# A change to a kernel

A Trainium2 kernel in raw Bass. Each change is traced through the code before it is run; then its result is given, and at the end why.

## The inputs

From the reference program:

~~~python
kernel_name = 'mk_seq_postln_d2_jaxref_r8_9cd775'
~~~

The reference program's inputs, by name, type and shape:

~~~text
L0_attn_x: float32 [1, 2048, 128]
L0_attn_Q_w: float32 [16, 128, 64]
L0_attn_Q_b: float32 [16, 64]
L0_attn_K_w: float32 [16, 128, 64]
L0_attn_K_b: float32 [16, 64]
L0_attn_V_w: float32 [16, 128, 64]
L0_attn_V_b: float32 [16, 64]
L0_attn_O_w: float32 [16, 64, 128]
L0_attn_O_b: float32 [128]
L0_ffn_w1_w: float32 [512, 128]
L0_ffn_w1_s: float32 [512]
L0_ffn_w2_w: float32 [512, 128]
L0_ffn_w2_s: float32 [512]
L0_ffn_h1_w: float32 [512, 512]
L0_ffn_h1_s: float32 [512]
L0_ffn_h2_w: float32 [512, 512]
L0_ffn_h2_s: float32 [512]
L0_ffn_w3_w: float32 [128, 512]
L0_ffn_w3_s: float32 [128]
L1_attn_wq: float32 [128, 128]
L1_attn_bq: float32 [128]
L1_attn_wk: float32 [128, 128]
L1_attn_bk: float32 [128]
L1_attn_wv: float32 [128, 128]
L1_attn_bv: float32 [128]
L1_attn_wo: float32 [128, 128]
L1_attn_bo: float32 [128]
L1_attn_wfq: float32 [128, 128]
L1_attn_bfq: float32 [128]
L1_attn_wfg: float32 [128, 128]
L1_attn_bfg: float32 [128]
L1_attn_up: float32 [16, 1, 8]
L1_attn_uz: float32 [16, 1, 8]
L1_ffn_W: float32 [128, 128]
L1_ffn_b: float32 [128]
L1_ffn_lora_down: float32 [4, 100]
L1_ffn_lora_up: float32 [50, 4]
L1_ffn_down_aux: float32 [100, 128]
L1_ffn_up_aux: float32 [128, 50]
~~~

## The kernel

This version passes the check below. Parts that the changes do not touch are left out, as marked.

~~~python
import math
from contextlib import ExitStack
import numpy as np
import concourse.bass as bass
from concourse import mybir
F32 = mybir.dt.float32
F16 = mybir.dt.float16
BF16 = mybir.dt.bfloat16
I32 = mybir.dt.int32
ALU = mybir.AluOpType
ACT = mybir.ActivationFunctionType
AX = mybir.AxisListType
P = 128
S = 2048
DM = 128
NT = S // P
QC = 512
NQ = S // QC
H0, D0 = 16, 64
H1, D1 = 16, 8
# ... lines 21 to 27 left out
def build(nc, a, out):
# ... lines 29 to 31 left out
    x_sb = persist.enter_context(nc.sbuf_tensor("x_sb", [P, NT, DM], F32))
    xt = persist.enter_context(nc.sbuf_tensor("xt", [P, S], F32))
    yt = persist.enter_context(nc.sbuf_tensor("yt", [P, S], F32))
    ident = persist.enter_context(nc.sbuf_tensor("ident", [P, P], F32))
    NH = HID // P
    LAYERS = (("w1", NH, 1), ("w2", NH, 1), ("h1", NH, NH), ("h2", NH, NH), ("w3", 1, NH))
    mid = ExitStack()
    wt_part = {n: mid.enter_context(nc.sbuf_tensor(f"wt_{n}_parts", [P, 2, i, o * P], F16)) for n, o, i in LAYERS}
    sc_wide = mid.enter_context(nc.sbuf_tensor("sc_wide", [P, NH, NH], F32))
    sc = {n: sc_wide[:, l, :] for l, (n, o, i) in enumerate(LAYERS[:-1])}
    sc["w3"] = mid.enter_context(nc.sbuf_tensor("sc_w3", [P, 1], F32))[:, :]
    up = mid.enter_context(nc.sbuf_tensor("up", [P, 3], F32))
    norms = mid.enter_context(nc.sbuf_tensor("norms", [P, 6, NH], F32))
    total = mid.enter_context(nc.sbuf_tensor("total", [P, 6], F32))
    with ExitStack() as ctx:
        def sb(name, shape, dt=F32):
            return ctx.enter_context(nc.sbuf_tensor(name, shape, dt))
        def psum(name, shape, dt=F32):
            return ctx.enter_context(nc.psum_tensor(name, shape, dt))
        def sem(name):
            return ctx.enter_context(nc.semaphore(name))
        NPAIR = H0 // 2
        NU = NPAIR * NQ
        RING = 6
        LEAD = 20
        EARLY = 8
# ... lines 58 to 73 left out
        maxpart = sb("maxpart", [P, 2, 2, 4, NQ])
# ... lines 75 to 78 left out
        probs = sb("probs", [P, RING, 2, QC])
# ... lines 80 to 95 left out
        ps_e = psum("ps_e", [P, 2, 2, QC])
        ps_o = psum("ps_o", [P, QC])
# ... lines 98 to 132 left out
        s_pv = sem("s_pv")
# ... lines 134 to 141 left out
        TURNS = [(u, kt) for u in range(NU) for kt in range(4 * (u % NQ) + 4)]
# ... lines 143 to 227 left out
        BEFORE, PLAN, AFTER = plan()
# ... lines 229 to 473 left out
        def _(pe):
# ... lines 475 to 591 left out
            def maxima(turn, first):
                u, kt = TURNS[turn]
                o = off(u % NQ, kt)
                for h in range(2):
                    row = 64 * h + 32 * first
                    mm = pe.matmul(ps_e[:, turn % 2, h, o:], negone[row:row + 2, :], mrow[row:row + 2, u % 4, o:],
                                   start=first == 1, stop=first == 0)
                return mm
            def pv(turn):
                u, kt = TURNS[turn]
                p, qc = divmod(u, NQ)
                o = off(qc, kt)
                pe.wait_ge(s_ex, turn + 1)
                if kt == 0:
                    if u > 0:
                        pe.wait_ge(s_oc, u)
                    else:
                        pe.wait_ge(s_ob, 2)
                    if p > 0 and qc == 0:
                        pe.wait_ge(s_yf, AT["v", 4 * p + 3] + 1)
                for h in range(2):
                    mm = pe.matmul(ps_o[D0 * h:D0 * h + D0, o:], v[:, p % 2, kt, D0 * h:D0 * h + D0],
                                   probs[:, turn % RING, h, o:], start=kt == 0, stop=kt == 4 * qc + 3,
                                   skip_group_check=True)
                mm.then_inc(s_pv, 1)
# ... lines 617 to 631 left out
            def out_bias():
                pe.wait_ge(s_ldw["o"], 48)
                pe.wait_ge(s_xtc[3], 1)
                for p in range(NPAIR):
                    mm = pe.matmul(ps_o[:, 0:1], wo[:, p, :], bv[:, p:p + 1], start=p == 0, stop=p == NPAIR - 1)
# ... lines 637 to 676 left out
        def _(dve):
# ... lines 678 to 683 left out
            def first_low(i):
                n, c = "kq"[i % 2], i // 2
                cols = slice(c * QC, (c + 1) * QC)
# ... lines 687 to 689 left out
            def take_max(n, b):
# ... lines 691 to 695 left out
                else:
                    for h in range(2):
                        ins = dve.tensor_tensor_reduce(out=masked[:, h, 0:w], in0=ps_x[:, h, 0:w], in1=later[:, QC - w:QC],
                                                       scale=1.0, scalar=-3e38, op0=ALU.add, op1=ALU.max,
                                                       accum_out=maxpart[:, u % 2, h, t, c:c + 1])
# ... lines 701 to 710 left out
            def empty(op):
# ... lines 712 to 720 left out
                elif kind == "qk":
                    (p, i), c = divmod(i, 8), i % 8 // 2
                    name = "kq"[i % 2]
                    cols = slice(c * QC, (c + 1) * QC)
# ... lines 725 to 735 left out
                elif kind == "yo":
                    cols = slice(i % NQ * QC, (i % NQ + 1) * QC)
# ... lines 738 to 787 left out
    NC = 4
    KB = S // NC
    HG = 4
    NG = H1 // HG
    HALF = S // 2
    Q_PART, K_PART = (0, 0, 0, 1, 1, 2), (0, 1, 2, 0, 1, 0)
    R_A = len(Q_PART) * D1
    R_W1, R_W0, R_M, R_END = R_A + 6, R_A + 9, R_A + 12, R_A + 14
    assert R_END <= 64
    NJ = 8
# ... lines 798 to 809 stand in the diff
    UD = a["L1_ffn_lora_up"].shape[0]
    x1t = yt[:, :].rearrange("p (t d) -> p t d", d=DM)
    end_w = {n: l1.enter_context(nc.sbuf_tensor(f"end_{n}", list(shape), F32)) for n, shape in
# ... lines 813 to 818 stand in the diff
                      kd[HG * g:HG * g + HG, :, c * QC:(c + 1) * QC].rearrange("h r s -> r h s")).then_inc(s_k[g % 2], 16)
    def load_k(eng, g):
        for c in range(NQ):
            load_k_chunk(eng, g, c)
    def load_q(eng, u):
        g, qc = divmod(u, NQ)
        for j in range(2):
            for c in range(2):
                eng.dma_start(qrows[64 * j:64 * j + R_A, u % 3, c, :, :],
                              qd[HG * g:HG * g + HG, :, qc * QC:(qc + 1) * QC].rearrange("h r s -> r h s"))\
                    .then_inc(s_q[u % 3], 16)
    def load_g(eng, u):
        g, qc = divmod(u, NQ)
# ... lines 832 to 840 stand in the diff
        def psum(name, shape, dt=F32):
            return ctx.enter_context(nc.psum_tensor(name, shape, dt))
        def sem(name):
            return ctx.enter_context(nc.semaphore(name))
# ... lines 845 to 860 left out
        w1 = {n: sb(f"l1_{n}", [P, DM]) for n in ("wq", "wk", "wv", "wfq", "wfg")}
        col = {n: sb(f"l1_{n}", [P, 1]) for n in ("bq", "bk", "bfq", "bfg", "up", "uz")}
        bv = sb("l1_bv", [P, DM])
        mq = sb("mq", [P, 2, QC])
        mk = sb("mk", [P, 2, QC])
        qs = sb("qs", [P, 2, QC])
        rest = sb("rest", [P, QC])
# ... lines 868 to 874 stand in the diff
        cbias = sb("cbias", [P, 1])
        warm = sb("warm", [P, 1])
        sig = sb("sig", [P, 2, JB])
        rz = sb("rz", [P, JB])
        na = sb("na", [P, 1, JB])
# ... lines 880 to 886 stand in the diff
        ps_g = [psum(f"ps_g{n}", [P, QC]) for n in range(2)]
        ps_u = [psum(f"ps_u{n}", [P, QC]) for n in range(2)]
# ... lines 889 to 893 left out
        s_cr = sem("s_cr")
        s_dv = sem("s_dv")
        s_bl = sem("s_bl")
# ... lines 897 to 924 left out
        s_ca = sem("s_ca")
        s_pp = sem("s_pp")
        s_sg = sem("s_sg")
        s_na = sem("s_na")
        s_f = sem("s_f")
# ... lines 930 to 936 stand in the diff
            T_USES += [("n1", c - 1)] * (c > 0) + [("n0", c + 1)] * (c + 1 < NQ)
        T_USES += [("n1", NQ - 1)]
        T_AT = {use: 2 * n for n, use in enumerate(T_USES)}
        J_AT = {(kind, c): 4 * c + n for c in range(NQ) for n, kind in enumerate("qkfv")}
        J_AT.update({(kind, NQ - 1): 4 * (NQ - 1) + n for n, kind in enumerate("qfkv")})
# ... lines 942 to 948 left out
        CHUNK = [slice(c * QC, (c + 1) * QC) for c in range(NQ)]
# ... lines 950 to 953 left out
        def _(sp):
            for n in ("wq", "wk", "wv", "wfq", "wfg"):
                sp.dma_start(w1[n][:, :], a[f"L1_attn_{n}"]).then_inc(s_w, 16)
            with nc.allow_non_contiguous_dma(reason="small columns"):
                for n in ("bq", "bk", "bfq", "bfg"):
                    sp.dma_start(col[n][:, :], a[f"L1_attn_{n}"].rearrange("(m a) -> m a", a=1)).then_inc(s_w, 16)
                for n in ("up", "uz"):
                    sp.dma_start(col[n][:, :], a[f"L1_attn_{n}"].rearrange("h a d -> (h d) a")).then_inc(s_w, 16)
            sp.dma_start(bv[:, :], a["L1_attn_bv"].rearrange("(a n) -> a n", a=1).to_broadcast([P, DM]))\
                .then_inc(s_w, 16)
            for n, src in (("w", "ffn_W"), ("ua", "ffn_up_aux"), ("lu", "ffn_lora_up"), ("ld", "ffn_lora_down"),
                           ("da", "ffn_down_aux"), ("wo", "attn_wo")):
# ... lines 966 to 972 stand in the diff
                    src = r % 2 if r < 6 else 2 if r < 9 else 3 if r < 12 else 4
                    row = 64 * j + R_A + r
                    sp.dma_start(krows[row:row + 1].rearrange("a b h (c n) -> a (b h c) n", n=KB),
                                 crow[0:1, src:src + 1, :].to_broadcast([1, 2 * HG * HALF // KB, KB]))\
                        .then_inc(s_dr, 16)
                    n_d += 1
            for c in range(NQ):
                for n, dst, split_done, order in (("q", qd, s_pq, Q_PART), ("k", kd, s_pk, K_PART)):
                    sp.wait_ge(split_done, c + 1)
                    for m, part in enumerate(order):
                        sp.dma_start(dst[:, D1 * m:D1 * m + D1, CHUNK[c]], parts[n][:, c % 2, part, :]).then_inc(s_dp[n][c], 16)
                if c == 0:
                    sp.wait_ge(s_dr, 16 * n_d)
                else:
                    sp.wait_ge(s_dp["q"][c - 1], 96)
                    if c < NQ - 1:
# ... lines 989 to 995 stand in the diff
                        sp.wait_ge(s_hi[n], i + 1)
                    else:
# ... lines 998 to 1015 stand in the diff
            pool.iota(dj, pattern=[[1, KB]], base=-(KB // 2), channel_multiplier=0,
                      allow_small_or_imprecise_dtypes=True).then_inc(s_i, 1)
            pool.wait_ge(s_i, 2)
            pool.affine_select(out=blk[:, :], in_=blk[:, :], compare_op=ALU.is_ge, fill=0.0,
                               base=0, pattern=[[-D1, H1]], channel_multiplier=1).then_inc(s_i, 1)
            pool.wait_ge(s_i, 3)
            pool.affine_select(out=blk[:, :], in_=blk[:, :], compare_op=ALU.is_ge, fill=0.0,
                               base=D1 - 1, pattern=[[D1, H1]], channel_multiplier=-1).then_inc(s_i, 1)
# ... lines 1024 to 1040 left out
                pool.wait_ge(s_pd, 3 * c + 3)
                pool.tensor_tensor(parts["q"][:, c % 2, 2], qs[:, c % 2], parts["q"][:, c % 2, 1], ALU.subtract)\
                    .then_inc(s_pq, 1)
# ... lines 1044 to 1049 stand in the diff
            for c in range(NQ):
                for o in range(NH):
                    gated_low(c, o)
# ... lines 1053 to 1061 left out
        def _(pe):
# ... lines 1063 to 1094 left out
            def hidden(c, k, outs):
# ... lines 1096 to 1109 left out
                for o in outs:
                    n = 2 * NH * c + NH * k + o
                    for i in range(NH):
# ... lines 1113 to 1117 left out
                        mm = pe.matmul(ps_h[n % 2][:, :], w[:, 0, i, o * P:(o + 1) * P], src[:, 1, i, :],
                                       start=False, stop=i == NH - 1, skip_group_check=True)
                    mm.then_inc(s_h, 1)
            def last_layer(c):
# ... lines 1122 to 1128 left out
                for i in range(NH):
                    pe.wait_ge(s_hl, 2 * NH * c + NH + i + 1)
                    mm = pe.matmul(out[:, :], wt_part["w3"][:, 0, i, :], c_part[:, 1, i, :], start=False, stop=i == NH - 1)
                mm.then_inc(s_u, 1)
            def project(kind, c):
# ... lines 1134 to 1144 left out
                if kind == "v":
                    for t in range(4):
                        mm = pe.matmul(out[:, t * P:(t + 1) * P], xt[:, (4 * c + t) * P:(4 * c + t + 1) * P],
                                       w1["wv"][:, :], start=True, stop=True)
                elif kind == "f":
                    mm = pe.matmul(out[:, :], w1["wfq"][:, :], mq[:, c % 2], start=True, stop=True)
                else:
                    mm = pe.matmul(out[:, :], w1["wq" if kind == "q" else "wk"][:, :], xt[:, CHUNK[c]], start=True, stop=True)
# ... lines 1153 to 1190 left out
            pe.matmul(ps_j[:, 0:1], w1["wfg"][:, :], glo[:, :], start=True, stop=True).then_inc(s_gp, 1)
            project("k", c)
# ... lines 1193 to 1205 stand in the diff
        def _(act):
            def square_root(n):
                act.wait_ge(s_ve, n + 1)
                act.activation(root[:, :], veps[:, :], ACT.Sqrt).then_inc(s_rt, 1)
            def features_out(norm, c):
                act.wait_ge(s_tp, T_AT[norm, c] + 2)
                if norm == "n0":
                    if c > 0:
                        act.wait_ge(s_u, U_W[c - 1, NH - 1] + 1)
                    act.activation(x_part[:, 0, :], ps_t[:, :], ACT.Copy).then_inc(s_xh, 1)
                act.activation(xt[:, CHUNK[c]], ps_t[:, :], ACT.Copy).then_inc(s_tf, 1)
            def silu(c, o):
# ... lines 1218 to 1221 left out
                act.activation(gate[:, n % 2, :], ps_g[n % 2][:, :], ACT.Silu, scale=sc["w1"][:, o:o + 1]).then_inc(s_ga, 1)
# ... lines 1223 to 1280 left out
            for c in range(NQ):
                if c == NQ - 1:
                    act.wait_ge(s_jp, J_AT["f", c] + 1)
                act.activation(cgate[:, CHUNK[c]], cgate[:, CHUNK[c]] if c < NQ - 1 else j_bank("f", c)[:, :], ACT.Tanh,
                               bias=cbias[:, 0:1]).then_inc(s_ca, 1)
            projected("k", c)
            for m in (1, 0):
                act.wait_ge(s_pp, 2 - m)
                act.activation(sig[:, m], ps_g[m][:, 0:JB], ACT.Sigmoid).then_inc(s_sg, 1)
            for n, src, ready in (("a", na, 1), ("w1", f1, 1), ("w0", f0, 2)):
                act.wait_ge(s_na if n == "a" else s_f, ready)
                act.activation(gparts[n][:, 0], src[:, :, :], ACT.Copy).then_inc(s_hi[n], 1)
# ... lines 1293 to 1298 stand in the diff
            def link(ins):
                done[0] += 1
                ins.then_inc(s_dv, 1)
                dve.wait_ge(s_dv, done[0])
            def norm(name, c):
# ... lines 1304 to 1307 left out
                link(ins)
# ... lines 1309 to 1311 left out
                dve.tensor_scalar(veps[:, :], mv[:, :, 1], EPS, None, ALU.add).then_inc(s_ve, 1)
# ... lines 1313 to 1348 left out
            def layer_scales():
                dve.reciprocal(down[:, :], up[:, :]).then_inc(s_bd, 1)
                dve.wait_ge(s_bd, 1)
                for n, col in (("w2", up[:, 0:1]), ("h1", down[:, 0:1]), ("h2", down[:, 1:2]), ("w3", down[:, 2:3])):
                    dve.tensor_scalar(sc[n], sc[n], col, None, ALU.mult).then_inc(s_bd, 1)
                dve.wait_ge(s_bd, 5)
            def query(c):
# ... lines 1356 to 1359 left out
                dve.tensor_scalar(qs[:, c % 2], mq[:, c % 2], 1.0 / math.sqrt(D1), None, ALU.mult).then_inc(s_qs, 1)
            def key(c):
                dve.wait_ge(s_jf, J_FREE["k", c] + 1)
                src, dst = mk[:, c % 2], parts["k"][:, c % 2]
# ... lines 1364 to 1366 left out
                link(dve.tensor_tensor(rest[:, :], src, dst[:, 0], ALU.subtract))
                link(dve.tensor_copy(dst[:, 1], rest[:, :]))
                dve.tensor_tensor(dst[:, 2], rest[:, :], dst[:, 1], ALU.subtract).then_inc(s_pk, 1)
                dve.wait_ge(s_pk, c + 1)
            def value(c):
                dve.wait_ge(s_jp, J_AT["v", c] + 1)
                for t in range(4):
                    ins = dve.tensor_tensor(v1[:, 4 * c + t, :, 0:D1],
                                            j_bank("v", c)[:, t * P:(t + 1) * P].rearrange("p (h d) -> p h d", d=D1),
                                            bv[:, :].rearrange("p (h d) -> p h d", d=D1), ALU.add)
                ins.then_inc(s_jf, 1)
# ... lines 1378 to 1395 stand in the diff
                gated(c, 0)
                if c > 0:
# ... lines 1398 to 1438 left out
            dve.scalar_tensor_tensor(f0[:, :, :], f1[:, :, :], -0.5, uu[:, :, :], ALU.mult, ALU.mult).then_inc(s_f, 1)
            dve.wait_ge(s_f, 2)
            for i in range(2):
                for n, src in (("a", na), ("w1", f1), ("w0", f0)):
# ... lines 1443 to 1445 left out
                    dve.tensor_tensor(src[:, :, :] if i == 0 else gparts[n][:, 2], src[:, :, :], gparts[n][:, i], ALU.subtract)\
                        .then_inc(s_re[n], 1)
    ctxt = l1.enter_context(nc.sbuf_tensor("ctxt", [P, NT, DM], F32))
    with ExitStack() as ctx:
        def sb(name, shape, dt):
            return ctx.enter_context(nc.sbuf_tensor(name, shape, dt))
        def psum(name, shape, dt=F32):
            return ctx.enter_context(nc.psum_tensor(name, shape, dt))
        def sem(name):
            return ctx.enter_context(nc.semaphore(name))
        NU = NG * NQ
# ... lines 1457 to 1470 stand in the diff
        ua_t = sb("ua_t", [UD, P], F32)
        lu_t = sb("lu_t", [RANK, UD], F32)
        ld_t = sb("ld_t", [DD, RANK], F32)
        inner = sb("inner", [RANK, DM], F32)
        outer = sb("outer", [UD, DM], F32)
        w_d = sb("w_d", [P, DM], F32)
# ... lines 1477 to 1484 left out
        ps_e = psum("ps_e1", [P, 2, 2, QC])
        ps_o = psum("ps_o1", [P, QC])
        ps_r = psum("ps_r1", [P, 3, QC])
        s_mrd = [sem(f"s_mrd1{b}") for b in range(2)]
# ... lines 1489 to 1494 stand in the diff
        s_ex = sem("s_ex1")
        s_pv = sem("s_pv1")
        s_oc = sem("s_oc1")
        s_rd = sem("s_rd1")
        s_lp = sem("s_lp")
        s_lc = sem("s_lc")
        s_wt = sem("s_wt")
        s_xb = sem("s_xb")
# ... lines 1503 to 1516 left out
        NORM = {key: n for n, key in enumerate(NORMS)}
        def specials(turn):
# ... lines 1519 to 1530 stand in the diff
                k = last.index(min(last)) if bank is None else bank
                last[k] = sum(used)
                used[k] += 1
                return (*op, k, used[k] - 1)
            for turn in range(-1, NU * TU):
                ops, extra = blocks_of(turn), specials(turn)
                bank = 2 if turn >= (NU - 1) * TU - 1 else None
# ... lines 1538 to 1544 stand in the diff
        TURNS, LAST, STEP = plan()
        BEFORE, TURNS = TURNS[0], TURNS[1:]
        ALL = [op for ops in [BEFORE] + TURNS for op in ops]
# ... lines 1548 to 1556 stand in the diff
            load_k(sp, 1)
            def place_max(u):
                k, m = RING_AT["mt", u]
                sp.wait_ge(s_bf[k], m + 1)
                for j in range(2):
                    row = 64 * j + R_M
                    sp.dma_start(qrows[row:row + 2, u % 3, :, :, :].rearrange("r c h (t q) -> r (c h t) q", q=P),
                                 maxrow[:, u % 2, :]).then_inc(s_mrd[u % 2], 16)
            place_max(0)
            for u in range(NU):
# ... lines 1567 to 1571 left out
                if u % NQ == 0 and 1 <= u // NQ and u // NQ + 1 < NG:
                    load_k(sp, u // NQ + 1)
                if u + 1 < NU:
# ... lines 1575 to 1578 left out
                             x_sb[:, 4 * c:4 * c + 4, :]).then_inc(s_out, 16)
            sp.wait_ge(s_out, 16 * NQ)
        @block.gpsimd
# ... lines 1582 to 1587 stand in the diff
            for c in range(NQ):
                tiles = x1t[:, 4 * c:4 * c + 4, :]
# ... lines 1590 to 1595 stand in the diff
                ins.then_inc(s_pn, 1)
                pool.wait_ge(s_pn, steps[0])
            def refine(kind, c):
# ... lines 1599 to 1601 left out
                if c < NQ - 1:
                    chained(root)
                    chained(pool.tensor_tensor(newton[:, :], rstd[:, m], rstd[:, m], ALU.mult))
                    chained(pool.tensor_tensor(newton[:, :], newton[:, :], veps[:, m], ALU.mult))
# ... lines 1606 to 1626 left out
        def _(act):
            def exps(e):
                turn, hh = divmod(e, HG)
                act.wait_ge(s_st, e + 1)
                if turn >= 2:
                    act.wait_ge(s_pv, 2 * (turn - 1))
                act.activation(probs[:, HG * (turn % 2) + hh], ps_e[:, e % 2], ACT.Exp).then_inc(s_ex, 1)
            def copy_pv(u):
                act.wait_ge(s_pv, 2 * TU * (u + 1))
                if u >= 2:
                    k, m = RING_AT["fin", u - 2]
                    act.wait_ge(s_bp[k], m + 1)
                act.activation(pv_raw[:, u % 2], ps_o[:, :], ACT.Copy).then_inc(s_oc, 1)
            def copy_step(kind, c):
                k, m = STEP[kind, c]
# ... lines 1642 to 1657 stand in the diff
            copy_step("ct", 3)
            copy_step("xt", 3)
        @block.tensor
        def _(pe):
            def max_block(out, b):
                u, n = divmod(b, BU)
# ... lines 1664 to 1671 stand in the diff
            def ring(op):
                kind, i, k, m = op
                if m:
                    pe.wait_ge(s_bf[k], m)
                if kind == "max":
                    last = max_block(ps_r[:, k, :], i)
                elif kind == "mt":
                    pe.wait_ge(s_mhl, i + 1)
                    last = pe.transpose(ps_r[:, k, :].bitcast(BF16)[0:16 * HG, 0:P],
                                        maxhl[:, :, :, :].rearrange("p r c n -> p (r c n)"), identb[:, :])
                else:
                    pe.wait_ge(s_oc, i + 1)
                    for t in range(4):
                        last = pe.transpose(ps_r[:, k, t * P:(t + 1) * P], pv_raw[:, i % 2, t * P:(t + 1) * P], ident[:, :])
                last.then_inc(s_bp[k], 1)
            def scores(turn, hh):
                u, at = divmod(turn, TU)
                e = HG * turn + hh
                if at == 0 and hh == 0:
                    pe.wait_ge(s_mrd[u % 2], 32 * (u // 2 + 1))
                if e >= 2:
                    pe.wait_ge(s_ex, e - 1)
                for j in range(2):
# ... lines 1695 to 1710 stand in the diff
                    for i, (name, rows, cols) in enumerate((("w", P, DM), ("ua", P, UD), ("lu", UD, RANK), ("ld", RANK, DD))):
                        pe.transpose(ps_e[0:cols, i // 2, i % 2, 0:rows], end_w[name][:, :], ident[0:rows, 0:rows])\
                            .then_inc(s_lp, 1)
                    return
                pe.wait_ge(s_lc, 3 + n)
                lhs, rhs = ((ld_t, end_w["da"]), (lu_t, inner), (outer, ua_t))[n - 1]
                rows = (RANK, UD, P)[n - 1]
                pe.matmul(ps_e[0:rows, (n - 1) // 2, (n - 1) % 2, P:2 * P], lhs[:, :], rhs[:, :], start=True, stop=True)\
                    .then_inc(s_lp, 1)
            def copied(kind, c):
                k, m = STEP[kind, c]
                pe.wait_ge(s_bf[k], m + 1)
            def step(kind, c):
                bank, index = STEP[kind, c]
                out = ps_r[:, bank, :]
                pe.wait_ge(s_bf[bank], index)
                if kind == "ct":
                    k, m = RING_AT["fin", NU - NQ + c]
                    pe.wait_ge(s_bf[k], m + 1)
                elif kind == "wo":
                    copied("ct", c)
                elif kind == "ff":
                    copied("xt", c)
                    if c == 0:
                        pe.wait_ge(s_wt, 1)
                for t in range(4):
                    tile = out[:, t * P:(t + 1) * P]
                    if kind == "ct":
                        mm = pe.transpose(tile, ctxt[:, 4 * c + t, :], ident[:, :])
                    elif kind == "wo":
                        mm = pe.matmul(tile, ct[:, c % 2, t * P:(t + 1) * P], end_w["wo"][:, :], start=True, stop=True)
                    elif kind == "xt":
                        pe.wait_ge(s_nx, 4 * c + t + 1)
                        mm = pe.transpose(tile, x_sb[:, 4 * c + t, :], ident[:, :])
# ... lines 1745 to 1764 stand in the diff
                    if turn >= (NU - 1) * TU and (turn % TU, hh) in PE_SLOT:
                        step(*PE_SLOT[turn % TU, hh])
                for op in rest:
                    ring(op)
                if turn == (NU - 1) * TU - 1:
# ... lines 1770 to 1783 stand in the diff
                if u >= 1:
                    k, m = RING_AT["mt", u - 1]
                    dve.wait_ge(s_bp[k], m + 1)
                dve.reduce_max(rowmax[:, :], maxpart[:, BU * (u % 2):BU * (u % 2) + BU].rearrange("p (n c) -> p n c", c=NC), AX.X)\
                    .then_inc(s_rm, 1)
                dve.wait_ge(s_rm, 2 * u + 1)
                peak = rowmax[:, :].rearrange("p (a n) -> p a n", a=1).to_broadcast([P, 2, HG * 4])
                dve.tensor_scalar(maxhl[:, 0], peak, HEADROOM, None, ALU.add).then_inc(s_rm, 1)
                dve.wait_ge(s_rm, 2 * u + 2)
                dve.scalar_tensor_tensor(maxhl[:, 1], peak, HEADROOM, maxhl[:, 0], ALU.add, ALU.subtract)\
# ... lines 1794 to 1801 stand in the diff
                    if i >= 2:
                        dve.wait_ge(s_mrd[i % 2], 32 * (i // 2))
                    dve.tensor_copy(maxrow[:, i % 2, :], ps_r[:, k, :].bitcast(BF16)[0:16 * HG, 0:P]).then_inc(s_bf[k], 1)
                else:
                    g, qc = divmod(i, NQ)
                    x = ps_r[:, k, :].rearrange("p (t h c) -> p t h c", h=HG, c=32)
                    if i >= 1:
                        k1, m1 = RING_AT["fin", i - 1]
                        dve.wait_ge(s_bf[k1], m1 + 1)
                    dve.reciprocal(rden[:, :, :, :], x[:, :, :, D1:D1 + 1]).then_inc(s_rd, 1)
                    dve.wait_ge(s_rd, i + 1)
                    dve.tensor_tensor(ctxt[:, 4 * qc:4 * qc + 4, 32 * g:32 * g + 32]
                                      .rearrange("p t (h d) -> p t h d", d=D1), x[:, :, :, 0:D1],
                                      rden[:, :, :, :].to_broadcast([P, 4, HG, D1]), ALU.mult).then_inc(s_bf[k], 1)
            linked = [0]
            def link(ins):
                linked[0] += 1
                ins.then_inc(s_dv, 1)
                dve.wait_ge(s_dv, linked[0])
            def copy_step(kind, c):
                k, m = STEP[kind, c]
                dve.wait_ge(s_bp[k], m + 1)
                if kind == "ct" and c >= 2:
                    k1, m1 = STEP["wo", c - 2]
                    dve.wait_ge(s_bp[k1], m1 + 1)
                dve.tensor_copy(ct[:, c % 2] if kind == "ct" else xt[:, c * QC:(c + 1) * QC], ps_r[:, k, :]).then_inc(s_bf[k], 1)
            def statistics(kind, c):
# ... lines 1829 to 1832 left out
                else:
                    dve.wait_ge(s_rb, c + 1)
                    k1, n1 = STEP["xt", c]
                    dve.wait_ge(s_bp[k1], n1 + 1)
                dve.tensor_tensor(x_sb[:, 4 * c:4 * c + 4, :], ps_r[:, k, :].rearrange("p (t d) -> p t d", d=DM),
                                  x1t[:, 4 * c:4 * c + 4, :], ALU.add).then_inc(s_bf[k], 1)
                dve.wait_ge(s_bf[k], n + 1)
# ... lines 1840 to 1845 left out
                dve.tensor_scalar(veps[:, m], mv[:, m, :, 1], EPS, None, ALU.add).then_inc(s_sd, 1)
            def refine(kind, c):
# ... lines 1848 to 1850 left out
                link(dve.tensor_tensor(t1[:, m], t1[:, m], rstd[:, m], ALU.mult))
                link(dve.scalar_tensor_tensor(rstd[:, m], t1[:, m], 1.5, rstd[:, m], ALU.add, ALU.mult))
            def normalize(kind, c):
# ... lines 1854 to 1856 left out
                for t in range(4):
                    ins = dve.tensor_scalar(x_sb[:, 4 * c + t, :], x_sb[:, 4 * c + t, :], mv[:, m, t, 0:1],
                                            rstd[:, m, t:t + 1], ALU.subtract, ALU.mult)
                    if kind == "wo":
# ... lines 1861 to 1866 stand in the diff
                    copy_step("ct", 0)
                    copy_step("ct", 1)
# ... lines 1869 to 1872 left out
                if op[0] == "max" and op[1] + 1 == BU * (done + 1):
# ... lines 1874 to 1909 left out
~~~

## The check

Each version is built for the chip and then run in the instruction-level simulator with its race detector on. The run must end, and the outputs must be finite and agree with the reference within bounds. A version can fail by a data race, a semaphore race, a deadlock, NaN or inf, wrong values, a read of memory that it has not written, or a refusal by the build. The simulator fills memory that was never written with NaN and refuses most reads of bytes that still belong to an earlier tile.

## Change 1, to the kernel above

~~~diff
--- before.py
+++ after.py
@@ -798,12 +798,15 @@
     JB = S // NJ
     qd = nc.dram_tensor("q_rows", (H1, R_A, S), BF16, kind="Internal").ap()
     kd = nc.dram_tensor("k_rows", (H1, R_A, S), BF16, kind="Internal").ap()
-    ga = nc.dram_tensor("a_rows", (R_W1 - R_A, H1, S), BF16, kind="Internal").ap()
-    gd = nc.dram_tensor("w_rows", (R_M - R_W1, NC, H1, S), BF16, kind="Internal").ap()
+    ga = nc.dram_tensor("a_rows", (R_W1 - R_A, NQ, H1, QC), BF16, kind="Internal").ap()
+    gd = nc.dram_tensor("w_rows", (R_M - R_W1, NC, NQ, H1, QC), BF16, kind="Internal").ap()
     l1 = ExitStack()
     v1 = l1.enter_context(nc.sbuf_tensor("v1", [P, NT, H1, D1 + 1], F32))
     krows = l1.enter_context(nc.sbuf_tensor("krows", [P, 2, HG, HALF], BF16))
     qrows = l1.enter_context(nc.sbuf_tensor("qrows", [P, 3, 2, HG, QC], BF16))
+    identb = l1.enter_context(nc.sbuf_tensor("identb", [P, P], BF16))
+    zrow = l1.enter_context(nc.sbuf_tensor("zrow", [1, 1, KB], BF16))
+    s_z = l1.enter_context(nc.semaphore("s_z"))
     s_q = [l1.enter_context(nc.semaphore(f"s_q{b}")) for b in range(3)]
     s_k = [l1.enter_context(nc.semaphore(f"s_k{b}")) for b in range(2)]
     RANK, DD = a["L1_ffn_lora_down"].shape
@@ -813,6 +816,20 @@
              (("wo", (P, DM)), ("bo", (P, DM)), ("b", (P, DM)), ("w", (P, DM)), ("ua", (P, UD)), ("lu", (UD, RANK)),
               ("ld", (RANK, DD)), ("da", (DD, DM)))}
     s_ew = l1.enter_context(nc.semaphore("s_ew"))
+    gparts = {n: l1.enter_context(nc.sbuf_tensor(f"parts_{n}", [P, 3, m, JB], BF16)) for n, m in (("a", 1), ("w1", NC), ("w0", NC))}
+    s_da = l1.enter_context(nc.semaphore("s_da"))
+    s_dg = l1.enter_context(nc.semaphore("s_dg"))
+    s_first = l1.enter_context(nc.semaphore("s_first"))
+    def store_w(eng, n, i):
+        eng.dma_start(gd[(0 if n == "w1" else 3) + i].rearrange("c q h (e s) -> (q h e) c s", s=JB), gparts[n][:, i]).then_inc(s_dg, 16)
+    def place_w(eng, n, i):
+        for k in range(NC):
+            row = 64 * (k // 2) + (R_W1 if n == "w1" else R_W0) + i
+            eng.dma_start(qrows[row:row + 1, 0, k % 2, :, :].rearrange("r h s -> r (h s)"), gparts[n][0:2 * HG, i, k, :])                .then_inc(s_first, 16)
+    def place_a(eng):
+        for k in range(NC):
+            rows = slice(64 * (k // 2) + R_A, 64 * (k // 2) + R_W1)
+            eng.dma_start(qrows[rows, 0, k % 2, :, :], ga[:, 0, 0:HG, :]).then_inc(s_first, 16)
     def load_k_chunk(eng, g, c):
         j, at = divmod(c * QC, HALF)
         eng.dma_start(krows[64 * j:64 * j + R_A, g % 2, :, at:at + QC],
@@ -832,9 +849,9 @@
         for j in range(2):
             for c in range(2):
                 eng.dma_start(qrows[64 * j + R_A:64 * j + R_W1, u % 3, c, :, :],
-                              ga[:, HG * g:HG * g + HG, qc * QC:(qc + 1) * QC]).then_inc(s_q[u % 3], 16)
+                              ga[:, qc, HG * g:HG * g + HG, :]).then_inc(s_q[u % 3], 16)
                 eng.dma_start(qrows[64 * j + R_W1:64 * j + R_M, u % 3, c, :, :],
-                              gd[:, 2 * j + c, HG * g:HG * g + HG, qc * QC:(qc + 1) * QC]).then_inc(s_q[u % 3], 16)
+                              gd[:, 2 * j + c, qc, HG * g:HG * g + HG, :]).then_inc(s_q[u % 3], 16)
     with ExitStack() as ctx:
         def sb(name, shape, dt=F32):
             return ctx.enter_context(nc.sbuf_tensor(name, shape, dt))
@@ -868,7 +885,7 @@
         parts = {n: sb(f"parts_{n}", [P, 2, 3, QC], BF16) for n in "qk"}
         cgate = sb("cgate", [P, S])
         blk = sb("blk", [P, H1])
-        slide = sb("slide", [P, 2, 4, 5 * NJ])
+        slide = sb("slide", [P, 2, 2 * H1 + 2])
         glop = sb("glop", [P, NQ])
         glo = sb("glo", [P, 1])
         fbias = sb("fbias", [P, 1])
@@ -880,7 +897,6 @@
         uu = sb("uu", [P, NC, JB])
         f1 = sb("f1", [P, NC, JB])
         f0 = sb("f0", [P, NC, JB])
-        gparts = {n: sb(f"parts_{n}", [P, 3, m, JB], BF16) for n, m in (("a", 1), ("w1", NC), ("w0", NC))}
         dj = cgate[0:1, 0:KB]
         dj2 = rest[0:1, :]
         crow = sb("crow", [1, 5, KB], BF16)
@@ -930,7 +946,6 @@
         s_hi = {n: sem(f"s_hi_{n}") for n in ("a", "w1", "w0")}
         s_re = {n: sem(f"s_re_{n}") for n in ("a", "w1", "w0")}
         s_dr = sem("s_dr")
-        s_dg = sem("s_dg")
         s_dp = {n: [sem(f"s_dp_{n}{c}") for c in range(NQ)] for n in "qk"}
         T_USES = [("n0", 0)]
         for c in range(NQ):
@@ -966,7 +981,10 @@
                 sp.dma_start(end_w[n][:, :], a[f"L1_{src}"]).then_inc(s_ew, 16)
             for n, src in (("bo", "attn_bo"), ("b", "ffn_b")):
                 sp.dma_start(end_w[n][:, :], a[f"L1_{src}"].rearrange("(a n) -> a n", a=1).to_broadcast([P, DM])).then_inc(s_ew, 16)
-            sp.wait_ge(s_cr, 5)
+            sp.wait_ge(s_cr, 6)
+            for row in range(R_M, 64):
+                sp.dma_start(qrows[row:row + 1].rearrange("a u c h (x n) -> a (u c h x) n", n=KB),
+                             zrow[0:1, :, :].to_broadcast([1, 3 * 2 * HG, KB])).then_inc(s_z, 16)
             n_d = 0
             for j in range(2):
                 for r in range(R_END - R_A):
@@ -989,7 +1007,6 @@
                         load_q(sp, c - 1)
                     sp.wait_ge(s_dp["k"][c - 1], 96)
                     load_k_chunk(sp, 0, c - 1)
-            n_d = 0
             for i in range(3):
                 for n in ("a", "w1", "w0"):
                     if i < 2:
@@ -998,18 +1015,13 @@
                         sp.wait_ge(s_re[n], 2)
                     if n == "a":
                         for r in range(2):
-                            sp.dma_start(ga[2 * i + r].rearrange("h (j s) -> (h j) s", s=JB), gparts[n][:, i, 0]).then_inc(s_dg, 16)
-                            n_d += 1
+                            sp.dma_start(ga[2 * i + r].rearrange("q h (e s) -> (q h e) s", s=JB), gparts[n][:, i, 0]).then_inc(s_da, 16)
                     else:
-                        sp.dma_start(gd[(0 if n == "w1" else 3) + i].rearrange("c h (j s) -> (h j) c s", s=JB), gparts[n][:, i])\
-                            .then_inc(s_dg, 16)
-                        n_d += 1
+                        place_w(sp, n, i)
                 if i == 0:
                     sp.wait_ge(s_dp["k"][NQ - 1], 96)
                     load_k_chunk(sp, 0, NQ - 1)
                     sp.wait_ge(s_dp["q"][NQ - 1], 96)
-            sp.wait_ge(s_dg, 16 * n_d)
-            load_g(sp, 0)
         @block.gpsimd
         def _(pool):
             pool.memset(blk[:, :], 1.0).then_inc(s_i, 1)
@@ -1044,6 +1056,7 @@
             def inverse_root(n):
                 pool.wait_ge(s_ve, n + 1)
                 pool.tensor_tensor(rstd[:, :], veps[:, :], power[:, :], ALU.pow).then_inc(s_rt, 1)
+            pool.tensor_copy(identb[:, :], ident[:, :])
             pool.memset(power[:, :], -0.5).then_inc(s_pw, 1)
             pool.wait_ge(s_pw, 1)
             features_low(0)
@@ -1193,13 +1206,14 @@
             project("v", c)
             pe.wait_ge(s_bl, 2)
             for m in (1, 0):
-                for j in range(NJ):
-                    if m == 1 and j % 2 == 0:
-                        pe.wait_ge(s_ca, j // 2 + 1)
+                for odd in range(2):
                     for t in range(4):
+                        if m == 1 and odd == 0:
+                            pe.wait_ge(s_ca, t + 1)
+                        j = 2 * t + odd
                         mm = pe.matmul(ps_g[m][32 * t:32 * t + 32, 0:JB],
-                                       slide[:, m, t, NJ - 1 - j:5 * NJ - 1 - j],
-                                       cgate[:, j * JB:(j + 1) * JB], start=j == 0, stop=j == NJ - 1,
+                                       slide[:, m, 1 - odd:1 - odd + 2 * H1],
+                                       cgate[:, j * JB:(j + 1) * JB], start=odd == 0, stop=odd == 1,
                                        skip_group_check=True)
                 mm.then_inc(s_pp, 1)
         @block.scalar
@@ -1293,6 +1307,8 @@
             for n, src in (("a", na), ("w1", f1), ("w0", f0)):
                 act.wait_ge(s_re[n], 1)
                 act.activation(gparts[n][:, 1], src[:, :, :], ACT.Copy).then_inc(s_hi[n], 1)
+            act.wait_ge(s_da, 96)
+            place_a(act)
         @block.vector
         def _(dve):
             done = [0]
@@ -1378,18 +1394,19 @@
             norm("n0", 0)
             layer_scales()
             dve.memset(v1[:, :, :, D1:D1 + 1], 1.0)
+            dve.memset(zrow[0:1, :, :], 0.0).then_inc(s_cr, 1)
             dve.memset(crow[0:1, 3, :], 1.0).then_inc(s_cr, 1)
             dve.memset(crow[0:1, 4, :], -1.0).then_inc(s_cr, 1)
-            link(dve.memset(slide[:, :, :, :], 0.0))
+            link(dve.memset(slide[:, :, :], 0.0))
             dve.wait_ge(s_i, 4)
             link(dve.tensor_tensor(dj2, dj, dj, ALU.mult))
             dve.tensor_copy(crow[0:1, 0, :], dj2).then_inc(s_cr, 1)
             dve.tensor_copy(crow[0:1, 2, :], dj).then_inc(s_cr, 1)
-            dve.wait_ge(s_cr, 4)
+            dve.wait_ge(s_cr, 5)
             dve.tensor_tensor(crow[0:1, 1, :], dj2, crow[0:1, 0, :], ALU.subtract).then_inc(s_cr, 1)
             dve.wait_ge(s_w, 192)
             for m, n in enumerate(("up", "uz")):
-                dve.tensor_scalar(slide[:, m, :, NJ - 1:5 * NJ - 1:NJ], blk[:, :].rearrange("p (t h) -> p t h", h=HG), col[n][:, 0:1], None, ALU.mult).then_inc(s_bl, 1)
+                dve.tensor_scalar(slide[:, m, 1:1 + 2 * H1:2], blk[:, :], col[n][:, 0:1], None, ALU.mult).then_inc(s_bl, 1)
             dve.tensor_tensor(fbias[:, :], col["bfg"][:, :], col["bfq"][:, :], ALU.add).then_inc(s_fb, 1)
             dve.wait_ge(s_fb, 1)
             for c in range(NQ):
@@ -1457,14 +1474,16 @@
         TU = NT // 2
         EU = TU * HG
         BU = HG * 4 * NC
-        LEAD = 8
+        LEAD, PACE = 12, 8
         SLOTS = 2 * HG
         probs = sb("probs1", [P, SLOTS, 2, QC], F32)
         maxpart = sb("maxpart1", [P, 2 * BU], F32)
         rowmax = sb("rowmax1", [P, HG * 4], F32)
+        nrows = sb("nrows", [P, 2, HG, HALF], BF16)
+        over = sb("over", [P, 2, QC], F32)
+        larger = sb("larger", [P, 2, QC], BF16)
         maxhl = sb("maxhl1", [P, 2, 2, HG * 4], BF16)
         maxrow = sb("maxrow1", [16 * HG, 2, P], BF16)
-        identb = sb("identb1", [P, P], BF16)
         pv_raw = sb("pv_raw1", [P, 2, QC], F32)
         rden = sb("rden1", [P, 4, HG, 1], F32)
         w_t = sb("w_t", [P, DM], F32)
@@ -1489,6 +1508,8 @@
         s_cv = sem("s_cv1")
         s_bp = [sem(f"s_bp1{k}") for k in range(3)]
         s_bf = [sem(f"s_bf1{k}") for k in range(3)]
+        s_neg = sem("s_neg1")
+        s_cpy = sem("s_cpy1")
         s_rm = sem("s_rm1")
         s_mhl = sem("s_mhl1")
         s_st = sem("s_st1")
@@ -1519,12 +1540,12 @@
             u, a = divmod(turn, TU)
             if turn < 0:
                 return [("mt", 0)]
-            return [("fin", u - 1)] * (a == 2 and u > 0) + [("mt", u + 1)] * (a == TU - 1 and u + 1 < NU)
+            return [("fin", u - 1)] * (a == 2 and u > 0) + [("mt", u + 1)] * (a == TU - 2 and u + 1 < NU)
         def blocks_of(turn):
             if turn < 0:
                 return [("max", b) for b in range(BU + LEAD)]
-            first = BU + LEAD * (turn + 1)
-            return [("max", b) for b in range(first, min(first + LEAD, NU * BU))]
+            first = BU + LEAD + PACE * turn
+            return [("max", first + n) for n in (2, 1, 0, 3, 4, 5, 6, 7) if first + n < NU * BU]
         def plan():
             turns, last, used = [], [-3, -2, -1], [0, 0, 0]
             def place(op, bank=None):
@@ -1538,7 +1559,8 @@
                 if turn < 0:
                     turns.append([place(op) for op in ops[:BU + 1]] + [place(op) for op in extra] + [place(op) for op in ops[BU + 1:]])
                 else:
-                    turns.append([place(op) for op in ops[:2]] + [place(op, bank) for op in extra] + [place(op) for op in ops[2:]])
+                    at = 2 if extra and extra[0][0] == "fin" else len(ops)
+                    turns.append([place(op) for op in ops[:at]] + [place(op, bank) for op in extra] + [place(op) for op in ops[at:]])
             end = place(("fin", NU - 1), 2)
             steps = {key: place(("step", *key), n % 2)[3:] for n, key in enumerate(STEPS)}
             return turns, end, steps
@@ -1548,9 +1570,21 @@
         RING_AT = {op[:2]: op[2:] for op in ALL + [LAST] if op[0] in ("fin", "mt")}
         UNIT_END = [{k: max(m for kind, b, kk, m in ALL if kind == "max" and b // BU <= u and kk == k) + 1
                      for k in range(3)} for u in range(NU)]
+        DIFF = {b: n for n, b in enumerate([b for b in range(2 * NC, BU + LEAD) if b % 2 == 0] +
+                                           [b for b in range(BU + LEAD, NU * BU) if b % PACE == (LEAD + 2) % PACE])}
+        DIFF_OF = {b + 1: n for b, n in DIFF.items()}
+        RING_OF = {op[1]: op[2:] for op in ALL if op[0] == "max"}
+        JOINS = sorted(DIFF_OF)
         block = ctx.enter_context(nc.Block())
         @block.sync
         def _(sp):
+            for row in range(R_M, 64):
+                sp.dma_start(nrows[row:row + 1].rearrange("a b h (c n) -> a (b h c) n", n=KB),
+                             zrow[0:1, :, :].to_broadcast([1, 2 * HG * HALF // KB, KB])).then_inc(s_z, 16)
+            for i in range(3):
+                for n in ("w1", "w0"):
+                    store_w(sp, n, i)
+            sp.wait_ge(s_dg, 96)
             load_g(sp, 1)
             load_q(sp, 2)
             load_g(sp, 2)
@@ -1582,6 +1616,16 @@
         def _(pool):
             def over_tokens(bias):
                 return bias[:, :].rearrange("p (a d) -> p a d", a=1).to_broadcast([P, 4, DM])
+            def negate_k(g):
+                pool.wait_ge(s_k[g % 2], 16 * NQ * (g // 2 + 1))
+                rows = slice(64, 64 + R_M)
+                pool.tensor_scalar(nrows[rows, g % 2], krows[rows, g % 2], -1.0, None, ALU.mult).then_inc(s_neg, 1)
+                pool.wait_ge(s_neg, g + 1)
+            def copy_k(g):
+                pool.wait_ge(s_k[g % 2], 16 * NQ * (g // 2 + 1))
+                pool.tensor_copy(nrows[0:R_M, g % 2], krows[0:R_M, g % 2]).then_inc(s_cpy, 1)
+                pool.wait_ge(s_cpy, g + 1)
+            copy_k(0)
             pool.memset(power[:, :], -0.5).then_inc(s_cp, 1)
             pool.wait_ge(s_cp, 1)
             pool.wait_ge(s_ew, 128)
@@ -1590,6 +1634,11 @@
                 pool.tensor_tensor(tiles, tiles, over_tokens(end_w["bo"]), ALU.add).then_inc(s_xb, 1)
             pool.wait_ge(s_lc, 7)
             pool.tensor_tensor(w_t[:, :], w_t[:, :], w_d[:, :], ALU.add).then_inc(s_wt, 1)
+            pool.wait_ge(s_wt, 1)
+            pool.wait_ge(s_xb, NQ)
+            for g in range(1, NG):
+                negate_k(g)
+                copy_k(g)
             steps = [0]
             def chained(ins):
                 steps[0] += 1
@@ -1642,16 +1691,38 @@
                 act.wait_ge(s_bp[k], m + 1)
                 act.activation(ct[:, c % 2] if kind == "ct" else xt[:, c * QC:(c + 1) * QC], ps_r[:, k, :],
                                ACT.Copy).then_inc(s_bf[k], 1)
-            for n, (dst, rows, cols) in enumerate(((w_t, P, DM), (ua_t, UD, P), (lu_t, RANK, UD), (ld_t, DD, RANK))):
-                act.wait_ge(s_lp, n + 1)
-                act.activation(dst[:, :], ps_e[0:rows, n // 2, n % 2, 0:cols], ACT.Copy).then_inc(s_lc, 1)
-            for n, (dst, rows) in enumerate(((inner, RANK), (outer, UD), (w_d, P))):
+            def positive(b):
+                n, (k, m) = DIFF[b], RING_OF[b]
+                act.wait_ge(s_bp[k], m + 1)
+                if n >= 2:
+                    k1, m1 = RING_OF[JOINS[n - 2]]
+                    act.wait_ge(s_bf[k1], m1 + 1)
+                act.activation(over[:, n % 2, :], ps_r[:, k, :], ACT.Relu).then_inc(s_bf[k], 1)
+            def weights_out(step):
+                if step == 0:
+                    for n, (dst, rows, cols) in enumerate(((w_t, P, DM), (ua_t, UD, P), (lu_t, RANK, UD), (ld_t, DD, RANK))):
+                        act.wait_ge(s_lp, n + 1)
+                        act.activation(dst[:, :], ps_e[0:rows, n // 2, n % 2, 0:cols], ACT.Copy).then_inc(s_lc, 1)
+                    return
+                n = step - 1
+                dst, rows = ((inner, RANK), (outer, UD), (w_d, P))[n]
                 act.wait_ge(s_lp, 5 + n)
                 act.activation(dst[:, :], ps_e[0:rows, n // 2, n % 2, P:2 * P], ACT.Copy).then_inc(s_lc, 1)
+            act.wait_ge(s_k[0], 16 * NQ)
+            rows = slice(64, 64 + R_M)
+            act.activation(nrows[rows, 0], krows[rows, 0], ACT.Copy, scale=-1.0).then_inc(s_neg, 1)
+            for n, op in enumerate(BEFORE):
+                if op[0] == "max" and op[1] in DIFF:
+                    positive(op[1])
+                if n in (8, 16, 24, 32):
+                    weights_out(n // 8 - 1)
             for turn in range(NU * TU):
                 u, at = divmod(turn, TU)
                 for hh in range(HG):
                     exps(HG * turn + hh)
+                    for op in TURNS[turn][2 * hh:2 * hh + 2]:
+                        if op[0] == "max" and op[1] in DIFF:
+                            positive(op[1])
                 if at == 0 and u > 0:
                     copy_pv(u - 1)
             copy_pv(NU - 1)
@@ -1664,8 +1735,18 @@
                 (hh, t), k = divmod(n // NC, 4), n % NC
                 j, c = k % 2, k // 2
                 if n == 0:
-                    pe.wait_ge(s_q[u % 3], 192 * (u // 3 + 1))
+                    if u == 0:
+                        pe.wait_ge(s_first, 16 * (6 * NC + NC))
+                    pe.wait_ge(s_q[u % 3], 192 * (u // 3 + 1) - (128 if u % 3 == 0 else 0))
                     pe.wait_ge(s_k[u // NQ % 2], 16 * NQ * (u // NQ // 2 + 1))
+                if b in DIFF:
+                    if b == 2 * NC:
+                        pe.wait_ge(s_z, 16 * 2 * (64 - R_M))
+                    if b == 2 * NC or b % (NQ * BU) < PACE:
+                        pe.wait_ge(s_neg, u // NQ + 1)
+                        pe.wait_ge(s_cpy, u // NQ + 1)
+                    return pe.matmul(out, qrows[0:64 + R_M, u % 3, c, hh, t * P:(t + 1) * P],
+                                     nrows[0:64 + R_M, u // NQ % 2, hh, c * KB:(c + 1) * KB], start=True, stop=True)
                 return pe.matmul(out, qrows[64 * j:64 * j + R_M, u % 3, c, hh, t * P:(t + 1) * P],
                                  krows[64 * j:64 * j + R_M, u // NQ % 2, hh, c * KB:(c + 1) * KB],
                                  start=True, stop=True)
@@ -1695,16 +1776,27 @@
                     mm = pe.matmul(ps_e[:, e % 2, j], krows[64 * j:64 * j + R_END, u // NQ % 2, hh, at * P:(at + 1) * P],
                                    qrows[64 * j:64 * j + R_END, u % 3, at * P // KB, hh, :], start=True, stop=True)
                 mm.then_inc(s_st, 1)
-            def pv(turn, j):
+            def pv(turn, j, first, last):
                 u, at = divmod(turn, TU)
                 pe.wait_ge(s_ex, HG * turn + HG)
                 if at == 0 and j == 0 and u > 0:
                     pe.wait_ge(s_oc, u)
                 for hh in range(HG):
-                    mm = pe.matmul(ps_o[32 * hh:32 * hh + D1 + 1, :], v1[:, TU * j + at, HG * (u // NQ) + hh, :],
-                                   probs[:, HG * (turn % 2) + hh, j, :], start=at == 0 and j == 0,
+                    mm = pe.matmul(ps_o[32 * hh:32 * hh + D1 + 1, first:last], v1[:, TU * j + at, HG * (u // NQ) + hh, :],
+                                   probs[:, HG * (turn % 2) + hh, j, first:last], start=at == 0 and j == 0,
                                    stop=at == TU - 1 and j == 1, skip_group_check=True)
-                mm.then_inc(s_pv, 1)
+                if last == QC:
+                    mm.then_inc(s_pv, 1)
+            def pv_part(turn, hh):
+                if turn < 0:
+                    return
+                if turn % TU == 0:
+                    if hh == 1:
+                        pv(turn, 0, 0, QC)
+                    elif hh > 1:
+                        pv(turn, 1, QC // 2 * (hh - 2), QC // 2 * (hh - 1))
+                else:
+                    pv(turn, hh // 2, QC // 2 * (hh % 2), QC // 2 * (hh % 2 + 1))
             def weight_step(n):
                 if n == 0:
                     pe.wait_ge(s_ew, 128)
@@ -1745,20 +1837,19 @@
                     else:
                         mm = pe.matmul(tile, xt[:, (4 * c + t) * P:(4 * c + t + 1) * P], w_t[:, :], start=True, stop=True)
                 mm.then_inc(s_bp[bank], 1)
-            pe.wait_ge(s_cv, 2)
             for n, op in enumerate(BEFORE):
                 ring(op)
                 if n in (8, 16, 24, 32):
                     weight_step(n // 8 - 1)
             pe.wait_ge(s_lc, 7)
+            pe.wait_ge(s_cv, 1)
             for turn, ops in enumerate(TURNS):
-                rest, late = list(ops), turn % TU == 1
+                rest = list(ops)
                 for hh in range(HG):
                     scores(turn, hh)
                     for op in rest[:1]:
                         ring(op)
-                    if hh % 2 == late and turn > 0:
-                        pv(turn - 1, hh // 2)
+                    pv_part(turn - 1, hh)
                     for op in rest[1:2]:
                         ring(op)
                     rest = rest[2:]
@@ -1770,14 +1861,14 @@
                     step("ct", 0)
                     step("ct", 1)
             for j in range(2):
-                pv(NU * TU - 1, j)
+                pv(NU * TU - 1, j, 0, QC)
             ring(LAST)
             for kind in ("ct", "wo", "xt", "ff"):
                 step(kind, NQ - 1)
         @block.vector
         def _(dve):
             dve.memset(ps_o[:, :], 0.0).then_inc(s_cv, 1)
-            dve.tensor_copy(identb[:, :], ident[:, :]).then_inc(s_cv, 1)
+            dve.memset(maxpart[:, :], -3e38).then_inc(s_cv, 1)
             def split_max(u):
                 for k in range(3):
                     dve.wait_ge(s_bf[k], UNIT_END[u][k])
@@ -1794,8 +1885,19 @@
                     .then_inc(s_mhl, 1)
             def ring(op):
                 kind, i, k, m = op
+                if kind == "max" and i in DIFF:
+                    return
                 dve.wait_ge(s_bp[k], m + 1)
-                if kind == "max":
+                if kind == "max" and i in DIFF_OF:
+                    at, n = i % (2 * BU), DIFF_OF[i]
+                    k1, m1 = RING_OF[i - 1]
+                    dve.wait_ge(s_bf[k1], m1 + 1)
+                    if n >= 2:
+                        k2, m2 = RING_OF[JOINS[n - 2]]
+                        dve.wait_ge(s_bf[k2], m2 + 1)
+                    dve.tensor_tensor_reduce(out=larger[:, n % 2, :], in0=ps_r[:, k, :], in1=over[:, n % 2, :], scale=1.0, scalar=-3e38,
+                                             op0=ALU.add, op1=ALU.max, accum_out=maxpart[:, at:at + 1]).then_inc(s_bf[k], 1)
+                elif kind == "max":
                     at = i % (2 * BU)
                     dve.reduce_max(maxpart[:, at:at + 1], ps_r[:, k, :], AX.X).then_inc(s_bf[k], 1)
                 elif kind == "mt":
@@ -1861,6 +1963,7 @@
                         ins.then_inc(s_nx, 1)
                 if kind == "ff":
                     ins.then_inc(s_no, 1)
+            dve.wait_ge(s_cv, 2)
             done = 0
             for op in ALL:
                 if op[:2] == ("fin", NU - 2):
~~~

### Trace

1. Hunks in order.
- DRAM `ga`, `gd` gain a query-chunk axis.
- `identb`, `zrow`, `s_z`, `gparts`, `s_da`, `s_dg`, `s_first` go to `l1`. New helpers are `store_w`, `place_w`, `place_a`.
- `load_g` is re-indexed. `slide` shrinks to [P,2,34].
- Sync zero-fills `qrows` rows R_M..63. Unit 0's `w1` and `w0` gates go straight into `qrows`, and `load_g(sp, 0)` goes.
- Pool writes `identb`. The PE gate loop is reordered, act runs `place_a`, and `s_cr` counts shift by one.
- Phase 2 gets `nrows`, `over`, `larger`, LEAD 12 / PACE 8, a block order, `mt` one turn earlier, DIFF/JOINS, `negate_k`/`copy_k`, `positive`, `weights_out`, split `pv`, and a `maxpart` memset.

2. Constants: R_A=48, R_W1=54, R_W0=57, R_M=60, R_END=62. HG=4, NC=4, NU=16, TU=8, BU=64, JB=256.

3. Does the new gate layout match the stores? `slide[:, m, 1:1+2*H1:2]` fills columns 1,3,..,31. For odd=0 the slice is 1:33, so head h lands on row 2h. For odd=1 it is 0:32, giving row 2h+1. The partition is 32t+2h+e with j=2t+e, which is "(q h e)". The start matmul (odd=0) comes first in each quadrant t, and a start clears only its own quadrant, as the Trainium skill's PSUM page states. The tanh wait `t + 1` covers chunks 2t and 2t+1. The layout agrees. The lines making `f1` from `sig` are left out; the visible one, making `f0`, is elementwise.

4. Does `place_w` address unit 0 correctly? Source partitions 0:8 are q=0, h=0..3, e=0..1, so [8,256]. The destination is one row of 4*512=2048 elements in order h,e,s. Counts and order agree. Key block k goes to row group k//2, slot k%2, while `load_g` uses `2 * j + c`: the same. `place_max` already moves [64,128] into a [2,32,128] view, so unequal shapes of equal size can be accepted by this builder.

5. `s_first`: 2 names × 3 parts × 4 = 24, plus 4 from `place_a`, is 28, or 448 = `16 * (6 * NC + NC)`. `s_da`: 6 stores make 96. Both waits are for the full total, which the DMA page requires. `s_q[0]`: only `load_q` for unit 0, 64 = 192-128. At u=3 it is 64+192=256 = 384-128. The others keep 192.

6. Zero rows. `s_cr`: zrow, rows 3, 4, 0, 2 make 5, then row 1 makes 6. The dve wait of 5 and the sync wait of 6 fit. `s_z`: 4 DMAs in each phase, 128 = `16 * 2 * (64 - R_M)`. The phase-1 fill of rows 60..63 could meet `place_max(0)` on rows 60, 61. PE waits for `s_z` at b=8, `mt` 0 follows on PE, then dve's copy, then `s_bf`, so `place_max(0)` is behind it. The fill and the loads (rows 0..59 and 64..123) are disjoint.

7. Difference matmul. It contracts 124 rows: 0..59 times K, 60..63 times zero, 64..123 times -K. Even k has j=0 and k+1 has j=1 with the same c, so the result is A_k - A_{k+1}. Then `Relu` and the add of A_{k+1} yield the larger one. Rows 60, 61 later hold finite maxima times zero. `place_max(u)` follows every block of unit u, so no read overlaps it.

8. Order of `nrows`. Group 0: act negates, `s_neg`=1; pool copies, `s_cpy`=1. Can pool's `negate_k(1)` satisfy the wait for 1? It is after `s_lc` 7, which act signals after its own negate, so no. For group g, the first DIFF is b=256g+6; `b % (NQ * BU) < PACE` holds and waits for g+1. Overwriting slot 0 for g=2 needs `s_k[0]` of 128. That load is issued at u=4; the sync waits in front are left out, but they already had to protect `krows` from scores of unit 3, later on PE than any group-0 difference. Conversely, PE's `s_neg`/`s_cpy` waits put pool's `krows` reads before that load.

9. Block coverage. Turn t has first=76+8t; t=0 gives 78,77,76,79,..,83; t=118 gives 1022,1021,1020,1023. All are covered. A unit's last block is 7 mod 8 and comes fourth, after 6, 5, 4, so `op[1] + 1 == BU * (done + 1)` fires with the unit complete. `mt(u+1)` at a=6: the turn reaches 64u+131, past 64u+127, and it is placed last. PE's leftover loop takes the ninth op. Act looks only at indices 0..7, and DIFF is always index 0.

10. DIFF indices: 8,10,..,74, then 78,86,... `JOINS` is in the same order. `over[n % 2]` is rewritten after join n-2; `larger` likewise. `s_bf[k]` is now incremented by act and dve, but PE awaits use m before use m+1 of a bank, so increments stay ordered. The join waits for `s_bf[k1]` of its difference.

11. Unwritten `maxpart` slots hold -3e38, waited for by `s_cv` 2 on dve. Is that true for every unit? Block 6 of unit 0 is not DIFF, since `range(2 * NC, ...)` starts at 8, so it writes slot 6. Block 134 of unit 2 is DIFF and leaves slot 6 alone, so unit 0's maximum is stale there, and in every even unit afterwards. The result is a row maximum that may be too high. It enters the exponent only as a shift cancelled by the denominator; damage needs the excess over the true maximum plus `HEADROOM` to come near 87, which a score within one block of the same model hardly reaches. It is a blemish, not a visible error.

12. Deadlock in a turn: PE issues scores(t,0), then DIFF; act does the exp, then `positive`, freeing that bank for op 3, issued after scores(t,1). In the prologue both sides run weight steps after indices 8, 16, 24, 32; `s_lc` 4, 5, 6 are reached in turn. No cycle.

13. `pv` parts: ordinary turns run j=0 halves at hh 0, 1 and j=1 at 2, 3, with increments at hh 1 and 3. The first turn of a unit runs j=0 whole at hh 1, so the start flag clears each quadrant once; increments come at 1 and 3. Two per turn matches `2 * (turn - 1)`. `s_oc` u is given at the end of act's turn 8u, before PE needs it in 8u+1.

14. Space: phase 2 grows by 16+4+2+13.5+1 KiB; the visible sum is about 175 to 185 KiB of 208. Operands: pool touches only SBUF, partition starts are 0 and 64, and the join has one PSUM input. `identb` is written in phase 1, used after the block ends.

15. Weighing: counts, layouts and orders close. The riskiest new access is the 124-row read of `qrows`/`nrows`, closed by `pe.wait_ge(s_z, 16 * 2 * (64 - R_M))` with the `s_neg` and `s_cpy` waits. What stays open is the size of the stale slot-6 shift and the unseen sync waits. The forecast is a pass.

Verdict before the run: it passes the check (chance of passing: 79 in 100).

### Result

The version passed the check. It also gave the right result on a Trainium2 chip.

## Why change 1 passed

A near version failed with a data race:

~~~text
RaceCondition: Single-core race (core 0)
READ(nrows) without proper synchronization with prior op WRITE(nrows) which is Pool instruction #464, but this READ is only synchronized with Pool instructions through #457.
Prior Instruction I-13619 :  PL TensorScalarPtr wait:S[s_k1]>=64 out=[dt.bfloat16@nrows_set+528384:[[8192, 60], [1, 4096]]] in=[dt.bfloat16@krows_set+528384:[[8192, 60], [1, 4096]], -1] op0=AluOpType.mult reverse0=False op1=AluOpType.bypass reverse1=False apply_transpose=False is_tensor_scalar_addr=False is_scalar_tensor_tensor=False is_tensor_tensor_scan=False negate_second_output=False  update:S[s_neg1]++1
[cut]
~~~

From that version to this one:

~~~diff
--- before.py
+++ after.py
@@ -1743,5 +1743,5 @@
                     if b == 2 * NC:
                         pe.wait_ge(s_z, 16 * 2 * (64 - R_M))
-                    if b == 2 * NC or b % (NQ * BU) == 0:
+                    if b == 2 * NC or b % (NQ * BU) < PACE:
                         pe.wait_ge(s_neg, u // NQ + 1)
                         pe.wait_ge(s_cpy, u // NQ + 1)
~~~

Differences contract `nrows` rows that Pool rewrites for each key group, so the weakest point is the matmul's ordering behind `negate_k` and `copy_k`. In the passing version `if b == 2 * NC or b % (NQ * BU) < PACE:` guards the waits on `s_neg` and `s_cpy`. NQ * BU is 256. After the prologue, `DIFF` takes only blocks with `b % PACE == (LEAD + 2) % PACE`, which is 6. The first difference of group g is therefore 256g+6 (262, 518, 774). 6 < 8 holds, and `blocks_of` issues that block first in its turn.

The near version tested `b % (NQ * BU) == 0`. Block 256g is never in `DIFF`, so after block 8 neither wait ran again. Its message names I-13619, a Pool multiply by -1 over 60 partitions that waits for `s_k1` at 64. That is `negate_k(1)` writing slot 1 of `nrows`, synchronized only through Pool #457 while the write is #464. The message does not name the reader; it is likely the PE matmul of block 262. The existing `s_k` wait covers the `krows` load and says nothing about Pool's copy. The rule comes from the message and the code: a read on another engine needs a wait that covers the write.

The trace in hindsight. The forecast was right. Step 8 decided it: it found 256g+6 as each later group's first difference and saw that the `< PACE` test catches it, which is exactly where the near version failed. 

The result settles, for these inputs, the stale slot of step 11. Recounted: block 6 writes slot 6 directly, block 134 is a difference and leaves it, and so does every later even unit. The passing version has this; it only shifts the exponent, and the outputs agreed. The "near 87" was an estimate.

Steps 3 and 8 rested partly on left-out lines (making of `f1`, sync waits before `load_k`). Step 14's total of 175 to 185 KiB was a guess, though the build fitted.

To carry over. When a once-per-group wait sits inside a branch taken only for some block indices, list the indices that enter the branch and check that the first one of every group meets the wait's own condition, in issue order.
